# A change to a kernel

A Trainium2 kernel in raw Bass. Each change is traced through the code before it is run; then its result is given, and at the end why.

## The inputs

From the reference program:

~~~python
kernel_name = 'mk_sandwich_d1_jaxref_r4_3aec03'
~~~

The reference program's inputs, by name, type and shape:

~~~text
L0_attn_x: float32 [8, 512, 512]
L0_attn_W_DKV: float32 [512, 128]
L0_attn_b_DKV: float32 [128]
L0_attn_W_DQ: float32 [512, 128]
L0_attn_b_DQ: float32 [128]
L0_attn_W_UK: float32 [128, 512]
L0_attn_b_UK: float32 [512]
L0_attn_W_UV: float32 [128, 512]
L0_attn_b_UV: float32 [512]
L0_attn_W_UQ: float32 [128, 512]
L0_attn_b_UQ: float32 [512]
L0_attn_W_KR: float32 [512, 32]
L0_attn_b_KR: float32 [32]
L0_attn_W_QR: float32 [512, 32]
L0_attn_b_QR: float32 [32]
L0_attn_W_O: float32 [512, 512]
L0_attn_b_O: float32 [512]
L0_ffn_router_weight: float32 [16, 512]
L0_ffn_e_bias: float32 [16]
L0_ffn_w_up: float32 [16, 512, 256]
L0_ffn_w_down: float32 [16, 256, 512]
L0_ffn_shared_up: float32 [512, 1024]
L0_ffn_shared_down: float32 [1024, 512]
~~~

## The kernel

This version passes the check below. Parts that the changes do not touch are left out, as marked.

~~~python
from contextlib import ExitStack
import concourse.bass as bass
from concourse import mybir
F32 = mybir.dt.float32
F32R = mybir.dt.float32r
I32 = mybir.dt.int32
ALU = mybir.AluOpType
ACT = mybir.ActivationFunctionType
AX = mybir.AxisListType
P = 128
D = 512
B = 8
S = 512
T = B * S
NT = T // P
H = 16
HD = 32
LAT = 128
E = 16
FI = 256
SI = 1024
NTILE = (2 * T - E) // P + E
NROW = NTILE * P
EPS = 1e-5
SCALE = 1.0 / (HD ** 0.5)
class Plan:
    ENGINES = ("tensor", "vector", "scalar", "gpsimd", "sync")
    def __init__(self, new_sem):
        self.new_sem = new_sem
        self.queue = {e: [] for e in self.ENGINES}
        self.sem = {e: new_sem("s_" + e) for e in self.ENGINES}
        self.count = {e: 0 for e in self.ENGINES}
        self.dma_sem = {}
        self.dma_count = {}
        self.at = {}
    def op(self, engine, fn, waits=(), done=None):
        self.queue[engine].append((fn, tuple(waits), done is not None and (self.sem[engine], 1)))
        if done is not None:
            self.count[engine] += 1
            self.at[done] = (self.sem[engine], self.count[engine])
    def dma(self, engine, sem, copies, waits=(), done=None):
        if sem not in self.dma_sem:
            self.dma_sem[sem] = self.new_sem("d_" + sem)
            self.dma_count[sem] = 0
        for n, fn in enumerate(copies):
            self.queue[engine].append((fn, tuple(waits) if n == 0 else (), (self.dma_sem[sem], 16)))
            self.dma_count[sem] += 16
        if done is not None:
            self.at[done] = (self.dma_sem[sem], self.dma_count[sem])
    def last(self, name):
        out = []
        for e in ("tensor", "vector", "scalar", "gpsimd"):
            if self.count[e]:
                self.at[f"{name} {e}"] = (self.sem[e], self.count[e])
                out.append(f"{name} {e}")
        for s, c in self.dma_count.items():
            self.at[f"{name} {s}"] = (self.dma_sem[s], c)
            out.append(f"{name} {s}")
        return out
    def run(self, engine, eng):
        reached = {}
        for fn, waits, inc in self.queue[engine]:
            for w in waits:
                if w is None:
                    continue
# ... lines 66 to 73 left out
    def __init__(self, n):
        self.n, self.k, self.held = n, 0, [None] * n
    def next(self, reader):
        i = self.k % self.n
        self.k += 1
        before, self.held[i] = self.held[i], reader
        return i, before
class Carve:
    def __init__(self, room):
        self.room, self.at = room, 0
    def __call__(self, shape, dtype=F32):
# ... lines 85 to 96 left out
def placer(nc, stack, tag):
    n = [0]
    def place(shape, dtype=F32):
        n[0] += 1
        return stack.enter_context(nc.sbuf_tensor(f"{tag}{n[0]}", shape, dtype))[:]
    return place
def variance(pl, tag, mv, w, waits):
    pl.op("vector", lambda e: e.tensor_scalar(w[:, 0, :], mv[:, :, 1], EPS, None, ALU.add), waits, f"{tag} ve")
def root(pl, tag, w):
    pl.op("scalar", lambda e: e.activation(w[:, 1, :], w[:, 0, :], ACT.Sqrt), [f"{tag} ve"], f"{tag} sq")
def inverse_root(pl, tag, w):
    ve, s0, r0, t, r = (w[:, i, :] for i in range(5))
    pl.op("vector", lambda e: e.reciprocal(r0, s0), [f"{tag} sq"], f"{tag} r0")
    pl.op("vector", lambda e: e.tensor_tensor(t, r0, r0, ALU.mult), [f"{tag} r0"], f"{tag} t1")
    pl.op("vector", lambda e: e.tensor_tensor(t, t, ve, ALU.mult), [f"{tag} t1"], f"{tag} t2")
    pl.op("vector", lambda e: e.tensor_scalar(t, t, -0.5, 1.5, ALU.mult, ALU.add), [f"{tag} t2"], f"{tag} t3")
    pl.op("vector", lambda e: e.tensor_tensor(r, r0, t, ALU.mult), [f"{tag} t3"], f"{tag} rstd")
def quick_root(pl, tag, w, steps):
    ve, t, r = w[:, 0, :], w[:, 1, :], w[:, 4, :]
    if 0 in steps:
# ... lines 117 to 124 left out
def offset(pl, tag, mv, w):
    pl.op("vector", lambda e: e.scalar_tensor_tensor(out=w[:, 3, :], in0=mv[:, :, 0], scalar=-1.0, in1=w[:, 4, :],
                                                     op0=ALU.mult, op1=ALU.mult), [f"{tag} rstd"], f"{tag} off")
def nested(pl, waits, engines):
    for n in engines:
        pl.queue[n].append((lambda e: e.nop(), tuple(waits), False))
def loader(pl):
    def raw(a):
        return a.bitcast(F32) if a.dtype == F32R else a
    def load(eng, sem, pairs, done, waits=()):
        pl.dma(eng, sem, [lambda e, o=o, i=i: e.dma_start(raw(o), raw(i)) for o, i in pairs], waits, done)
    return load
def program(nc, ins, out):
    x_d = ins["L0_attn_x"].rearrange("b (t p) d -> b p t d", p=P)
    out_d = out.rearrange("b s d -> (b s) d")
    dram = lambda n, shape: nc.dram_tensor(n, shape, F32).ap()
    x1_d, h_d, sh_d = (dram(n, [T, D]) for n in ("x1_scratch", "h_scratch", "sh_scratch"))
# ... lines 142 to 144 left out
    with ExitStack() as ctx:
        pl = Plan(lambda name: ctx.enter_context(nc.semaphore(name)))
        sb = lambda n, s: ctx.enter_context(nc.sbuf_tensor(n, s, F32))
        ident = sb("ident", [P, P])
        lg = sb("lg", [P, NT, E])
        banks = [ctx.enter_context(nc.psum_tensor(f"bank{i}", [P, S], F32)) for i in range(8)]
# ... lines 151 to 163 left out
        def _(e):
            pl.run("tensor", e)
        @block.vector
        def _(e):
            pl.run("vector", e)
        @block.scalar
        def _(e):
            pl.run("scalar", e)
        @block.gpsimd
        def _(e):
            pl.run("gpsimd", e)
        @block.sync
        def _(e):
            pl.run("sync", e)
def attention(pl, ins, tile, ahead, banks, ident, lg, x_d, x1_d, h_d, hT_d, kq_d):
    NG = 4
    NU = B * NG
    NP = 8
    RS = 3
# ... lines 183 to 185 left out
    KR = tile([P, 2, 4, S], F32R)
    pt = tile([P, NP, S])
    QR = tile([P, 2, 2, S], F32R)
# ... lines 189 to 220 left out
    mx = tile([P, 4, 4])
# ... lines 222 to 225 left out
    SC, MX, MS, CT = banks[0:2], banks[2:5], banks[5:7], banks[7]
    ms, mxr, scr, ptr = Ring(2), Ring(3), Ring(2), Ring(NP)
    load = loader(pl)
# ... lines 229 to 247 left out
    def front_load(b):
        if b < B:
            load("sync", "x", [(xt[:], x_d[b])], f"x {b}", [f"xT {b - 1}"])
    def front_norm(b):
        t = f"n{b}"
        def stat(half):
            for i in (2 * half, 2 * half + 1):
                pl.op("vector", lambda e, i=i: e.bn_stats(stats[:, i, :], xt[:, i, :]), [f"x {b} {i}" if b == 0 else f"x {b}"],
                      f"{t} st{i}")
            for i in (2 * half, 2 * half + 1):
                pl.op("vector", lambda e, i=i: e.bn_aggr(mv[:, i, :], stats[:, i, :]), [f"{t} st{i}"], f"{t} mv{i}")
            if half:
                variance(pl, t, mv, rw, [f"{t} mv{i}" for i in range(4)])
        def apply(half):
            for i in (2 * half, 2 * half + 1):
                pl.op("scalar", lambda e, i=i: e.activation(xt[:, i, :], xt[:, i, :], ACT.Identity, bias=rw[:, 3, i:i + 1],
                                                            scale=rw[:, 4, i:i + 1]), [f"{t} off"], f"xn {b} {i}")
        def spread(*steps):
            quick_root(pl, t, rw, steps)
            if 2 in steps:
                offset(pl, t, mv, rw)
        return [lambda: stat(0), lambda: stat(1), lambda: spread(0), lambda: spread(1), lambda: spread(2), lambda: apply(0), lambda: apply(1)]
    def front_transpose(b, k):
        ev = f"xnT {b} {k}"
        m, free = ms.next(ev)
        for i in range(4):
            pl.op("tensor", lambda e, i=i: e.transpose(MS[m][:, i * P:(i + 1) * P], xt[:, i, k * P:(k + 1) * P], ident[:]),
                  [free, f"xn {b} {i}", "ident"], f"xTp {b} {k}" if i == 3 else None)
        if k == 3:
            pl.at[f"xT {b}"] = pl.at[f"xTp {b} 3"]
        pl.op("scalar", lambda e: e.copy(xnT[:, k, :], MS[m][:]), [f"xTp {b} {k}", b and f"r {b - 1}" or None], ev)
# ... lines 279 to 294 left out
        used = [f"stack {NG * (b - 2) + 3}", f"KR {b - 2}"] if b >= 2 else []
# ... lines 296 to 302 left out
    def front_v(b, i):
        ev = f"v {b} {i}"
        m, free = ms.next(ev)
        mm = f"v {b} mm" if i == 3 else f"vm {b} {i}"
        pl.op("tensor", lambda e: e.matmul(MS[m][:], ckv[:, i * P:(i + 1) * P], wuv[:], start=True, stop=True),
              [free, f"ckv {b}", "w2"], mm)
        pl.op("scalar", lambda e: e.copy(v[:, b % 2, i, :], MS[m][:]),
              [mm] + ([f"pv {NG * (b - 2) + 3} 3"] if b >= 2 else []), ev)
# ... lines 311 to 335 left out
    def top(u, j, i):
        z = u % RS
        m, free = mxr.next(f"mx {u} {j} {i}")
        pl.op("tensor", lambda e: e.matmul(MX[m][:], Qc[:, z, j, i * P:(i + 1) * P], Kc[:, z, j, :], start=True, stop=True),
              [free, f"stack {u}"], f"mxm {u} {j} {i}")
        pl.op("vector", lambda e: e.tensor_reduce(mx[:, i, j:j + 1], MX[m][:], AX.X, ALU.max),
              [f"mxm {u} {j} {i}", u and f"mtp {u - 1}" or None], f"mx {u} {j} {i}")
    def top_rows(u):
        b = u // NG
        m, free = ms.next(f"m {u}")
        for i in range(4):
            pl.op("tensor", lambda e, i=i: e.transpose(MS[m][0:4, i * P:(i + 1) * P], mx[:, i, :], ident[:]),
                  [free, f"mx {u} 3 3"], f"mtp {u}" if i == 3 else None)
        pl.op("scalar", lambda e: e.mul(QR[64:68, b % 2, u % 2, :], MS[m][0:4, :], -1.0),
              [f"mtp {u}", u >= 2 and f"sc {u - 2} 3 3" or None], f"m {u}")
# ... lines 351 to 354 left out
        last = f"sc {u} {i} {j}"
# ... lines 356 to 359 left out
        p, used = ptr.next((f"pv {u} {i}", f"ac {u} {max(i, 1)} {j}"))
# ... lines 361 to 368 left out
    def values(u, i):
        b, g = u // NG, u % NG
        for j in range(4):
            h = 4 * g + j
            p = held[u, i, j]
            pl.op("tensor", lambda e, p=p, j=j, h=h: e.matmul(CT[HD * j:HD * j + HD, :], v[:, b % 2, i, h * HD:h * HD + HD],
                                                              pt[:, p, :], start=i == 0, stop=i == 3),
                  [f"ex {u} {i} {j}", f"v {b} {i}", u and f"ctxc {u - 1}" or None], f"pv {u} {i}" if j == 3 else None)
    def normalise(u):
        b, g = u // NG, u % NG
        def total():
            m, free = ms.next(f"rd {u}")
            for j in range(4):
                pl.op("tensor", lambda e, j=j: e.matmul(MS[m][HD * j:HD * j + HD, :], ones[:], acc[:, j, :], start=True, stop=True),
                      [free, f"ac {u} 3 {j}", "ones"], f"den {u}" if j == 3 else None)
            pl.op("scalar", lambda e: e.copy(rden, MS[m][:]), [f"den {u}", u and f"cx {u - 1}" or None], f"rd {u}")
        def part(n):
            cut = slice(n * P, (n + 1) * P)
            pl.op("vector", lambda e: e.reciprocal(rden[:, cut], rden[:, cut]), [f"rd {u}"], f"rden {u} {n}")
            if n == 3:
                pl.op("gpsimd", lambda e: e.tensor_tensor(ctxT[:, g, :], ctxT[:, g, :], rden, ALU.mult),
                      [f"ctxc {u}", f"rden {u} {n}"], f"cx {u}")
        return [total] + [lambda n=n: part(n) for n in range(4)]
    def keep(u):
        b, g = u // NG, u % NG
        pl.op("scalar", lambda e: e.copy(ctxT[:, g, :], CT[:]), [f"pv {u} 3", b and f"o {b - 1}" or None], f"ctxc {u}")
# ... lines 395 to 397 left out
        mm = f"o {b}" if i == 3 else f"om {b} {i}"
# ... lines 399 to 406 left out
    def again(b):
        old = [f"x1s {b - 1}", f"h {b - 1} 3"] if b else ["KR sel 1"]
        load("sync", "x2", [(xb[:], x_d[b])], f"x2 {b}", old)
    def norm(b, part):
# ... lines 411 to 419 left out
        def apply(half):
# ... lines 421 to 431 left out
            if half and part:
                load("sync", "h2s", [(hv[b], yb[:])], f"h2s {b}", [f"h {b} 3"])
        def spread(*steps):
            quick_root(pl, f"l{b} {part}", nrw[:, part], steps)
            if 2 in steps:
                offset(pl, f"l{b} {part}", nmv[:, part], nrw[:, part])
# ... lines 438 to 448 left out
    def route(b):
        m, free = ms.next(f"lg {b}")
        for i in range(4):
            for k in range(4):
                pl.op("tensor", lambda e, i=i, k=k: e.matmul(MS[m][:, i * E:(i + 1) * E], hs[:, k, i * P:(i + 1) * P],
                                                             rwT[:, k, :], start=k == 0, stop=k == 3),
                      [free, f"hT {b} {k}", "w3"], f"lgm {b}" if i == 3 and k == 3 else None)
        pl.op("vector", lambda e: e.tensor_copy(lg[:, 4 * b:4 * b + 4, :], MS[m][:, 0:4 * E].rearrange("p (t e) -> p t e", e=E)),
              [f"lgm {b}"], f"lg {b}")
    def after(b):
        return ([lambda i=i: project(b, i) for i in range(4)], norm(b, 0), norm(b, 1),
                [lambda k=k: turn(b, k) for k in range(4)] + [lambda: route(b)])
    def before(b):
        return ([lambda k=k: front_transpose(b, k) for k in range(4)],
                [lambda w=w: front_proj(b, w) for w in ("kv", "q", "r")], [lambda i=i: front_v(b, i) for i in range(4)])
    def mixed(a, b):
        out = []
        for i in range(max(len(a), len(b))):
            out += a[i:i + 1] + b[i:i + 1]
        return out
# ... lines 469 to 494 left out
    for u in range(NU):
# ... lines 496 to 501 left out
        if g < 3:
            other = before(b + 1)[g] if b + 1 < B else []
        else:
            other = front_norm(b + 2) if b + 2 < B else []
# ... lines 506 to 510 left out
        for step in range(16):
            i, j = divmod(step, 4)
            scores(u, i, j)
            while nt < len(tops) and nt < (step + 1) * 4 // 3 + 1:
                top(u + 1, *tops[nt])
                nt += 1
# ... lines 517 to 521 left out
            if step == 14 and tops:
                top_rows(u + 1)
            while nf < len(fill) and step and nf * 15 < len(fill) * step:
                fill[nf]()
                nf += 1
    values(NU - 1, 3)
    keep(NU - 1)
    again(B - 1)
    return normalise(NU - 1) + sum(after(B - 1), [])
WEIGHTS = 4 * FI + 2 * D
PLACES = [(e_ + 7) % E for e_ in range(E)]
def ffn_room(tile):
# ... lines 534 to 536 left out
    aT = tile([P, 8, S])
    ar = tile([P, 2, S])
    so = tile([P, 2, D])
    w = tile([P, E, WEIGHTS])
    te = tile([1, NTILE + 1], I32)
    sl1 = tile([P, NT], I32)
    sl2 = tile([P, NT], I32)
# ... lines 544 to 546 left out
    row = tile([P, P])
    slots = [(tile([P, NT]), tile([P, NT])) for _ in range(2)]
    idx = tile([P, NTILE], I32)
    return su, hT, sd, aT, ar, so, w, te, sl1, sl2, g1, g2, tok, row, slots, idx
def split_room(tile, R=8):
    sul = tile([P, 4, SI], F32R)
# ... lines 553 to 555 left out
    aTh = tile([P, 8, S], F32R)
    ar = tile([P, 2, S])
    sq = tile([P, 2, S])
    suh = tile([P, 4, SI], F32R)
    sdh = tile([P, 8, D], F32R)
# ... lines 561 to 565 left out
    rw = tile([P, R, 5, 1])
    return (sul, raw, hTh, sdl, aTh, ar, sq, suh, sdh, hTl, aTl), (ya, yc, x1, sh, stats, mv, rw)
def second_room(tile):
    tile([P, 9 * 4 * S])
    return tile([P, 4, SI]), tile([P, 8, D])
def first_loads(pl, ins, su, raw, hT_d):
    load = loader(pl)
    return {
        4 * B - 3: lambda: load("sync", "su", [(su, ins["L0_ffn_shared_up"].rearrange("(k p) n -> p k n", p=P))], "su",
                                [f"r {B - 1}", f"xT {B - 1}"]),
        4 * B - 2: lambda: load("sync", "hT0", [(raw, hT_d[0])], "hT2 0", [f"pv {4 * B - 5} 3", "hTs 0"]),
    }
def shared_expert(pl, load, ins, first, su, sd, parts, second, UP, DN, hT_d):
    sul, raw, hTh, sdl, aTh, ar, sq, suh, sdh, hTl, aTl = parts
    su2, sd2 = second
    LAST = NTILE - 1
    upr, dnr, arr = Ring(2), Ring(2), Ring(2)
    begun = [f"sc {4 * B - 1} 3 3", f"pv {4 * B - 1} 3", f"stack {4 * B - 1}", f"kq {4 * B - 1}", f"ac {4 * B - 1} 3 3",
             f"ex {4 * B - 1} 3 3", f"mx {4 * B - 1} 3 3"]
    passed = [f"ed {LAST}", f"ear {LAST}", f"yo {LAST}", f"yps {LAST - 1}", f"yps {LAST}"]
    word = ("high", "low")
    suv = ins["L0_ffn_shared_up"].rearrange("(k p) n -> p k n", p=P)
    sdv = ins["L0_ffn_shared_down"].rearrange("(k p) n -> p k n", p=P)
    since = lambda b: begun if b == 0 else passed if b == first else []
    def split(name, high, low, whole, waits):
        pl.op("scalar", lambda e: e.copy(high, whole), waits, f"{name} high")
        pl.op("vector", lambda e: e.tensor_tensor(low, whole, high, ALU.subtract), [f"{name} high"], f"{name} low")
    def split_h(b):
        for k in range(4):
            split(f"h{b} {k}", hTh[:, k, :], hTl[:, k, :], raw[:, k, :], [f"hT2 {b}", b and f"up {b - 1} 7" or None] + since(b))
        if b + 1 < B:
            load("sync", "hT0", [(raw, hT_d[b + 1])], f"hT2 {b + 1}", [f"h{b} {k} low" for k in range(4)] + [f"hTs {b + 1}"])
    def split_up(i):
        cut = slice(i * P, (i + 1) * P)
        split(f"su {i}", suh[:, :, cut], sul[:, :, cut], su[:, :, cut], ["su"] + begun)
    def split_down(k):
        split(f"sd {k}", sdh[:, k, :], sdl[:, k, :], sd[:, k, :], ["sd"] + begun)
    def reload():
        for n in range(4):
            cut = slice(2 * n * P, 2 * (n + 1) * P)
            load("sync", f"su2{n}", [(su2[:, :, cut], suv[:, :, cut])], f"su2 {n}", passed)
        load("sync", "sd2", [(sd2, sdv)], "sd2", passed)
    def round_up(i):
        cut = slice(i * P, (i + 1) * P)
        pl.op("scalar", lambda e: e.copy(suh[:, :, cut], su2[:, :, cut]), [f"su2 {i // 2}"], f"su2 {i} high")
    def round_down(k):
        pl.op("scalar", lambda e: e.copy(sdh[:, k, :], sd2[:, k, :]), ["sd2"], f"sd2 {k} high")
    def products(bank, left, right, waits, done, turn):
        pairs = sorted([(a, c, k) for a, c in ((0, 0), (0, 1), (1, 0)) for k in range(len(left))], key=turn)
        total = len(pairs)
        for n, (a, c, k) in enumerate(pairs):
            pl.op("tensor", lambda e, a=a, c=c, k=k, n=n: e.matmul(bank[:], left[k][a], right[k][c], start=n == 0, stop=n == total - 1),
                  waits(a, c, k), done if n == total - 1 else None)
    def run(b, step, take):
        ups, downs = (split_up, split_down) if b == 0 else (round_up, round_down)
        fresh = b in (0, first)
        part = lambda w, i, a: f"{w}2 {i} high" if b >= first and a == 0 else f"{w} {i} {word[a]}"
        if fresh:
            ups(0)
            split_h(b)
        for i in range(8):
            if fresh and i + 1 < 8:
                ups(i + 1)
            m, free = upr.next(f"ar {b} {i}")
            cut = slice(i * P, (i + 1) * P)
            products(UP[m], [(suh[:, k, cut], sul[:, k, cut]) for k in range(4)], [(hTh[:, k, :], hTl[:, k, :]) for k in range(4)],
                     lambda a, c, k: [free, part("su", i, a), f"h{b} {k} {word[c]}"] + since(b),
                     f"up {b} {i}", lambda x: x[0] == 0 if b == first else 0)
            r, used = arr.next(f"sq {b} {i}")
            pl.op("scalar", lambda e, m=m, r=r: e.activation(ar[:, r, :], UP[m][:], ACT.Relu), [f"up {b} {i}", used] + since(b), f"ar {b} {i}")
            old = [f"dn {b - 1} 3"] if b else []
            q = i % 2
            if i >= 2:
                last = f"aT{b} {i - 2} low"
            else:
                last = f"sos {b - 1} {i + 2}" if 0 < b <= first else f"aT{b - 1} {i + 6} low" if b else None
            pl.op("scalar", lambda e, r=r, i=i: e.activation(aTh[:, i, :], ar[:, r, :], ACT.Square), [f"ar {b} {i}"] + old + since(b),
                  f"aT{b} {i} high")
            pl.op("scalar", lambda e, r=r, q=q: e.activation(sq[:, q, :], ar[:, r, :], ACT.Square), [f"ar {b} {i}", last] + since(b),
                  f"sq {b} {i}")
            pl.op("vector", lambda e, q=q, i=i: e.tensor_tensor(aTl[:, i, :], sq[:, q, :], aTh[:, i, :], ALU.subtract),
                  [f"sq {b} {i}", f"aT{b} {i} high"] + old, f"aT{b} {i} low")
            if fresh and i >= 2:
                downs(i - 2)
            step(i)
        if fresh:
            downs(6)
            downs(7)
        if b + 1 < B and b + 1 != first:
            split_h(b + 1)
        for i in range(4):
            m, free = dnr.next(f"so {b} {i}")
            cut = slice(i * P, (i + 1) * P)
            products(DN[m], [(aTh[:, k, cut], aTl[:, k, cut]) for k in range(8)], [(sdh[:, k, :], sdl[:, k, :]) for k in range(8)],
                     lambda a, c, k: [free, f"aT{b} {k} {word[a]}", part("sd", k, c)], f"dn {b} {i}", lambda x: x[2])
            step(8 + i)
            take(b, i, DN[m])
    return run, reload
def feed_forward(pl, ins, room, parts, sums, second, banks, ident, lg, tail, out_d, x1_d, h_d, hT_d, sh_d, yp_d):
    FIRST = 4
    su, hT, sd, aT, ar, so, w, te, sl1, sl2, g1, g2, tok, row, slots, idx = room
    sq = parts[6]
    UP, DN, TR, T2 = banks[0:2], banks[2:4], (banks[4], banks[7]), banks[5:7]
    load = loader(pl)
    shv = sh_d.rearrange("(t p) d -> t p d", p=P)
    ypv = yp_d.rearrange("(t p) d -> t p d", p=P)
    over = [f"lg {B - 1}", f"x1s {B - 1}", f"h2s {B - 1}", f"hTs {B - 1}"]
    shared, reload = shared_expert(pl, load, ins, FIRST, su, sd, parts, second, UP, DN, hT_d)
    def store(b, i, bank):
        r = i % 2
        pl.op("scalar", lambda e: e.copy(sq[:, r, :], bank[:]),
              [f"dn {b} {i}", f"aT{b} {6 + r} low" if i < 2 else f"sos {b} {i - 2}"], f"so {b} {i}")
        load("sync", f"sos{r}", [(shv[4 * b + i], sq[:, r, :])], f"sos {b} {i}", [f"so {b} {i}"])
    def weights(engine, name, first, last, waits):
        load(engine, name, [pair for e_ in range(first, last) for pair in (
            (w[:, PLACES[e_], 0:4 * FI].rearrange("p (k n) -> p k n", n=FI), ins["L0_ffn_w_up"][e_].rearrange("(k p) n -> p k n", p=P)),
            (w[:, PLACES[e_], 4 * FI:].rearrange("p (k n) -> p k n", n=D), ins["L0_ffn_w_down"][e_].rearrange("(k p) n -> p k n", p=P)))],
            name, waits)
    load("sync", "sd", [(sd[:], ins["L0_ffn_shared_down"].rearrange("(k p) n -> p k n", p=P))], "sd", [f"sc {4 * B - 1} 3 3"])
    for f in tail[0:5]:
        f()
    early, late = choose(pl, ins, w[:, PLACES[4]:, :].rearrange("p e n -> p (e n)"), load, lg, TR, te, sl1, sl2, slots, g1, g2, over)
    def prepare():
        weights("sync", "ew0", 0, 4, over)
        load("sync", "tok", [(tok, ins["c_tok"]), (row, ins["c_row"].partition_broadcast(P))], "tok", over)
        early()
    space = w[:, PLACES[7]:, :].rearrange("p e n -> p (e n)")
    width = P + NTILE
    deep = 14
    made = []
    def spread(n):
        t, c = divmod(n, 2)
        q, r = slots[c]
        at = n % deep * width
        lhs, rhs = space[:, at:at + P], space[:, at + P:at + width]
        used = f"inv {n - deep}" if n >= deep else None
        pl.op("vector", lambda e: e.tensor_scalar(lhs, row, r[:, t:t + 1], None, ALU.is_equal), ["slots", "tok", used], f"one {n}")
        pl.op("vector", lambda e: e.tensor_scalar(rhs, row[:, 0:NTILE], q[:, t:t + 1], tok[:, t:t + 1], ALU.is_equal, ALU.mult),
              ["slots", "tok", used], f"two {n}")
        made.append(lambda: pl.op("tensor", lambda e: e.matmul(T2[0][:, 0:NTILE], lhs, rhs, start=n == 0, stop=n == 2 * NT - 1),
                                  [f"one {n}", f"two {n}"] + over, f"inv {n}"))
    def invert(first, last):
        for f in made:
            f()
        made.clear()
        for n in range(first, min(last, 2 * NT)):
            spread(n)
    pause = [lambda: None]
    beside = (tail[5:] + [prepare] + pause * 4 + [lambda: (late(), weights("gpsimd", "ew1", 4, 7, ["slots"]))] + pause * 5
              + [lambda n=n: invert(n, n + deep // 2) for n in range(0, 2 * NT + deep // 2, deep // 2)]
              + [lambda: (pl.op("vector", lambda e: e.tensor_copy(idx, T2[0][:, 0:NTILE]), [f"inv {2 * NT - 1}"], "idx"),
                          weights("gpsimd", "ew2", 7, 9, [f"inv {2 * NT - 1}"]))])
    def step(n):
        for _ in range(2 if len(beside) > 24 else 1):
            if beside:
                beside.pop(0)()
    for b in range(FIRST):
        shared(b, step, store)
    while beside:
        beside.pop(0)()
    b = FIRST - 1
    weights("sync", "ew3", 9, 11, [f"up {b} 7"])
    weights("sync", "ew4", 11, 13, [f"dn {b} 3"])
    weights("sync", "ew5", 13, 16, [f"dn {b} 3"])
    group = [0] * 4 + [1] * 3 + [2] * 2 + [3] * 2 + [4] * 2 + [5] * 3
    experts(pl, ident, load, h_d, idx, ypv, w, te, TR, T2, UP, DN, hT[:, 1], aT, ar, so,
            ["idx", f"up {b} 7"], [f"sq {b} 7", f"dn {b} 3", f"so {b} 3", f"sos {b} 2", f"sos {b} 3"],
            lambda i: [f"ew{n}" for n in range(group[min(i, E - 1)] + 1)])
    reload()
    combine(pl, load, shared, FIRST, sums, shv, x1_d, yp_d, out_d, sl1, sl2, g1, g2)
def choose(pl, ins, room, load, lg, TR, te, sl1, sl2, slots, g1, g2, over):
    n = [0]
    prev = list(over)
    def vec(fn, waits=(), done=None):
        name = done or f"choose {n[0]}"
        n[0] += 1
        pl.op("vector", fn, prev + list(waits), name)
        prev[:] = [name]
    room = Carve(room)
    tile = lambda name, shape, rows=P: room([rows] + shape)
    sc, s, msk, eq, oh1, oh2, A, cum, cu2, tmp = (tile(f"b{i}", [NT, E]) for i in range(10))
    tot = tile("tot", [NT, E])
    gs = tile("gs", [NT, 4])
    gm = tile("gm", [NT, 4])
    p4 = [tile(f"p4{i}", [NT * 4, 2]) for i in range(2)]
    q4 = [tile(f"q4{i}", [NT * 4]) for i in range(3)]
    mx = tile("mx", [NT])
    den = tile("den", [NT])
    whole = tile("whole", [NT]).bitcast(I32)
# ... lines 755 to 758 left out
    k128 = tile("k128", [NT])
    tid = tile("tid", [NTILE + 1])
    big = tile("big", [E * NT])
    tbig = tile("tbig", [NTILE + 1, E], 1)
    eb = tile("eb", [E])
    tri = tile("tri", [P])
    onesf = tile("onesf", [P])
    tef = tile("tef", [NTILE + 1], 1)
    tec = tile("tec", [NTILE + 1], 1)
    ntv = tile("ntv", [E])
    shp = [P, NT, E]
    flat = lambda a: a[:].rearrange("p t e -> p (t e)")
    def early():
        pl.op("gpsimd", lambda e: e.memset(onesf[:], 1.0), over, "onesf")
        load("sync", "cc", [(eb[:], ins["L0_ffn_e_bias"].partition_broadcast(P)), (tri[:], ins["c_tri"]),
                            (cst[:], ins["c_desc"].partition_broadcast(P)),
                            (low[:], ins["c_low"].rearrange("a b -> (a b)").partition_broadcast(P).rearrange("p (a b) -> p a b", b=4)),
                            (upp[:], ins["c_upp"].rearrange("a b -> (a b)").partition_broadcast(P).rearrange("p (a b) -> p a b", b=4)),
                            (k128[:], ins["c_k128"].partition_broadcast(P)),
                            (tid[:], ins["c_tid"].partition_broadcast(P))], "cc", over)
        pl.op("scalar", lambda e: e.activation(sc[:], lg[:], ACT.Sigmoid), prev, "sig")
        vec(lambda e: e.tensor_tensor(s[:], sc[:], eb[:].unsqueeze(1).broadcast_to(shp), ALU.add), ["sig", "cc"])
        pr = s[:].rearrange("p t (g h c) -> p (t g) h c", g=4, c=2)
        vec(lambda e: e.tensor_tensor(p4[0][:], pr[:, :, :, 0], pr[:, :, :, 1], ALU.max))
        vec(lambda e: e.tensor_tensor(p4[1][:], pr[:, :, :, 0], pr[:, :, :, 1], ALU.min))
        vec(lambda e: e.tensor_tensor(q4[0][:], p4[0][:, :, 0], p4[0][:, :, 1], ALU.max))
        vec(lambda e: e.tensor_tensor(q4[1][:], p4[0][:, :, 0], p4[0][:, :, 1], ALU.min))
        vec(lambda e: e.tensor_tensor(q4[2][:], p4[1][:, :, 0], p4[1][:, :, 1], ALU.max))
        vec(lambda e: e.tensor_tensor(q4[1][:], q4[1][:], q4[2][:], ALU.max))
        vec(lambda e: e.tensor_tensor(gs[:].rearrange("p t g -> p (t g)"), q4[0][:], q4[1][:], ALU.add))
        s44 = [P, NT, 4, 4]
        t4 = tmp[:].rearrange("p t (i j) -> p t i j", j=4)
        e4 = eq[:].rearrange("p t (i j) -> p t i j", j=4)
        gi = gs[:].unsqueeze(3).broadcast_to(s44)
        gj = gs[:].unsqueeze(2).broadcast_to(s44)
        vec(lambda e: e.tensor_tensor(t4, gj, gi, ALU.is_gt))
        vec(lambda e: e.tensor_tensor(e4, gj, gi, ALU.is_ge))
        vec(lambda e: e.tensor_tensor(t4, t4, upp[:].unsqueeze(1).broadcast_to(s44), ALU.mult))
        vec(lambda e: e.tensor_tensor(e4, e4, low[:].unsqueeze(1).broadcast_to(s44), ALU.mult))
        vec(lambda e: e.tensor_tensor(t4, t4, e4, ALU.add))
        vec(lambda e: e.tensor_reduce(gm[:], t4, AX.X, ALU.add))
        vec(lambda e: e.tensor_scalar(gm[:], gm[:], 1.5, None, ALU.is_lt))
        vec(lambda e: e.tensor_tensor(msk[:].rearrange("p t (g c) -> p t g c", c=4), s[:].rearrange("p t (g c) -> p t g c", c=4),
                                      gm[:].unsqueeze(3).broadcast_to(s44), ALU.mult))
        for oh, g in ((oh1, g1), (oh2, g2)):
            vec(lambda e: e.tensor_reduce(mx[:], msk[:], AX.X, ALU.max))
            vec(lambda e: e.tensor_tensor(eq[:], msk[:], mx[:].unsqueeze(2).broadcast_to(shp), ALU.is_equal))
            vec(lambda e: e.tensor_tensor(eq[:], eq[:], cst[:].unsqueeze(1).broadcast_to(shp), ALU.mult))
            vec(lambda e: e.tensor_reduce(mx[:], eq[:], AX.X, ALU.max))
            vec(lambda e, oh=oh: e.tensor_tensor(oh[:], eq[:], mx[:].unsqueeze(2).broadcast_to(shp), ALU.is_equal))
            vec(lambda e, oh=oh: e.tensor_tensor(tmp[:], oh[:], sc[:], ALU.mult))
            vec(lambda e, g=g: e.tensor_reduce(g[:], tmp[:], AX.X, ALU.add))
            if oh is oh1:
                vec(lambda e: e.scalar_tensor_tensor(out=msk[:], in0=oh1[:], scalar=-3.0e38, in1=msk[:], op0=ALU.mult, op1=ALU.add))
        vec(lambda e: e.tensor_tensor(den[:], g1[:], g2[:], ALU.add))
        vec(lambda e: e.tensor_scalar(den[:], den[:], 1e-20, None, ALU.add))
        vec(lambda e: e.reciprocal(den[:], den[:]))
        vec(lambda e: e.tensor_tensor(g1[:], g1[:], den[:], ALU.mult))
        vec(lambda e: e.tensor_tensor(g2[:], g2[:], den[:], ALU.mult), done="weights")
        vec(lambda e: e.tensor_tensor(A[:], oh1[:], oh2[:], ALU.add), done="A")
    def late():
        m0, m1 = 0, 1
        pl.op("tensor", lambda e: e.matmul(TR[m0][:], tri[:], flat(A), start=True, stop=True), ["A", "cc", f"ctxc {4 * B - 1}", f"mx {4 * B - 1} 3 3"], "prefix mm")
        pl.op("tensor", lambda e: e.matmul(TR[m1][:], onesf[:], flat(A), start=True, stop=True), ["A", "onesf"], "total mm")
        vec(lambda e: e.tensor_copy(flat(tot), TR[m1][:]), ["total mm"], "total")
        a, c = cum, cu2
        vec(lambda e: e.tensor_copy(flat(cum), flat(tot)))
        for sh in (1, 2, 4, 8, 16):
            vec(lambda e, a=a, c=c, sh=sh: e.tensor_tensor(c[:, sh:, :], a[:, sh:, :], a[:, :NT - sh, :], ALU.add))
            vec(lambda e, a=a, c=c, sh=sh: e.tensor_copy(c[:, :sh, :], a[:, :sh, :]))
            a, c = c, a
        bv = big[:].rearrange("p (e k) -> p e k", k=NT)
        vec(lambda e: e.tensor_tensor(bv, a[:, NT - 1, :].unsqueeze(2).broadcast_to([P, E, NT]),
                                      k128[:].unsqueeze(1).broadcast_to([P, E, NT]), ALU.is_gt))
        x, y = 0, 1
        vec(lambda e: e.tensor_reduce(ntv[:], bv, AX.X, ALU.add))
        vec(lambda e: e.tensor_scalar(ntv[:], ntv[:], 1.0, None, ALU.max))
        vec(lambda e: e.tensor_copy(nte[:, 0, :], ntv[:]))
        for sh in (1, 2, 4, 8):
            vec(lambda e, x=x, y=y, sh=sh: e.tensor_tensor(nte[:, y, sh:], nte[:, x, sh:], nte[:, x, :E - sh], ALU.add))
            vec(lambda e, x=x, y=y, sh=sh: e.tensor_copy(nte[:, y, :sh], nte[:, x, :sh]))
            x, y = y, x
        s1 = [1, NTILE + 1, E]
        vec(lambda e: e.tensor_tensor(tbig[:], nte[0:1, x, :].unsqueeze(1).broadcast_to(s1),
                                      tid[0:1, :].unsqueeze(2).broadcast_to(s1), ALU.is_le))
        vec(lambda e: e.tensor_reduce(tef[:], tbig[:], AX.X, ALU.add))
        vec(lambda e: e.tensor_scalar(tef[:], tef[:], float(E - 1), float(PLACES[0]), ALU.min, ALU.add))
        vec(lambda e: e.tensor_scalar(tec[:], tef[:], float(E), float(-E), ALU.is_ge, ALU.mult))
        vec(lambda e: e.tensor_tensor(tef[:], tef[:], tec[:], ALU.add))
        vec(lambda e: e.tensor_scalar(tef[:], tef[:], float(WEIGHTS), None, ALU.mult))
        vec(lambda e: e.tensor_copy(te[:], tef[:]), done="te")
        vec(lambda e: e.tensor_tensor(nte[:, y, :], nte[:, x, :], ntv[:], ALU.subtract))
        vec(lambda e: e.tensor_scalar(nte[:, y, :], nte[:, y, :], float(P), None, ALU.mult))
        vec(lambda e: e.tensor_tensor(flat(a), flat(a), flat(tot), ALU.subtract))
        vec(lambda e: e.tensor_tensor(a[:], a[:], nte[:, y, :].unsqueeze(1).broadcast_to(shp), ALU.add))
        vec(lambda e: e.tensor_tensor(flat(a), flat(a), TR[m0][:], ALU.add), ["prefix mm"], "prefix")
        for oh, sl, nm in ((oh1, sl1, "sl1"), (oh2, sl2, "sl2")):
            vec(lambda e, oh=oh: e.tensor_tensor(tmp[:], oh[:], a[:], ALU.mult))
            vec(lambda e: e.tensor_reduce(mx[:], tmp[:], AX.X, ALU.add))
            vec(lambda e, sl=sl: e.tensor_copy(sl[:], mx[:]), done=nm)
        for (q, r), sl in zip(slots, (sl1, sl2)):
            vec(lambda e, sl=sl: e.tensor_copy(mx[:], sl[:]))
            vec(lambda e: e.tensor_scalar(den[:], mx[:], 1.0 / P, 0.5 / P - 0.5, ALU.mult, ALU.add))
            vec(lambda e: e.tensor_copy(whole[:], den[:]))
            vec(lambda e, q=q: e.tensor_copy(q, whole[:]))
            vec(lambda e, q=q, r=r: e.scalar_tensor_tensor(out=r, in0=q, scalar=-float(P), in1=mx[:], op0=ALU.mult, op1=ALU.add))
            vec(lambda e, r=r: e.tensor_scalar(den[:], r, float(P), None, ALU.is_ge))
            vec(lambda e, r=r: e.tensor_scalar(mx[:], r, 0.0, None, ALU.is_lt))
            vec(lambda e: e.tensor_tensor(den[:], den[:], mx[:], ALU.subtract))
            vec(lambda e, q=q: e.tensor_tensor(q, q, den[:], ALU.add))
            vec(lambda e, r=r: e.scalar_tensor_tensor(out=r, in0=den[:], scalar=-float(P), in1=r, op0=ALU.mult, op1=ALU.add))
        pl.at["slots"] = pl.at[prev[0]]
    return early, late
def experts(pl, ident, load, h_d, idx, ypv, w, te, TR, T2, UP, DN, ht, room, ar, yo, start, before, loaded):
    htr, yor = Ring(4), Ring(2)
    hTt = room[:, 3:5, :]
    aT = room[:, 5, :].rearrange("p (z f) -> p z f", z=2)
    av = ar[:, :, FI:]
    ar = ar[:, :, 0:FI]
    hbuf = {}
    def fetch(i):
        k, used = htr.next(f"eT {i}")
        hbuf[i] = k
        pl.dma("gpsimd", f"ht{k}", [
            lambda e: e.indirect_dma_start(ht[:, k, :], None, h_d, bass.IndirectOffsetOnAxis(idx[:, i:i + 1], 0))],
            [used] + (start if i < 4 else []), f"ht {i}")
    for i in range(4):
        fetch(i)
    w = w.rearrange("p e n -> p (e n)")
    reg = {}
    def turn(i):
        z = i % 2
        for k in range(4):
            pl.op("tensor", lambda e, k=k: e.transpose(TR[z][:, k * P:(k + 1) * P], ht[:, hbuf[i], k * P:(k + 1) * P], ident[:]),
                  [f"ht {i}", f"hTt {i - 2}" if i >= 2 else "prefix"], f"eT {i}" if k == 3 else None)
        pl.op("scalar", lambda e: e.copy(hTt[:, z, :], TR[z][:]), [f"eT {i}"] + ([f"eu {i - 2}"] if i >= 2 else before), f"hTt {i}")
        if i + 4 < NTILE:
            fetch(i + 4)
    def up(i):
        z = i % 2
        def go(e, k):
            if k == 0:
                reg[i] = e.value_load(te[0:1, i:i + 1], min_val=0, max_val=(E - 1) * WEIGHTS)
            return e.matmul(UP[z][:, 0:FI], hTt[:, z, k * P:(k + 1) * P], w[:, bass.ds(reg[i] + k * FI, FI)],
                            start=k == 0, stop=k == 3)
        for k in range(4):
            pl.op("tensor", lambda e, k=k: go(e, k), [f"hTt {i}", "te"] + loaded(i) + ([f"ear {i - 2}"] if i >= 2 else before),
                  f"eu {i}" if k == 3 else None)
        pl.op("scalar", lambda e: e.activation(ar[:, z, :], UP[z][:, 0:FI], ACT.Relu), [f"eu {i}", f"eav {i - 2}" if i >= 2 else None],
              f"ear {i}")
        pl.op("vector", lambda e: e.tensor_tensor(av[:, z, :], ar[:, z, :], ar[:, z, :], ALU.mult),
              [f"ear {i}", f"eT2 {i - 2}" if i >= 2 else None], f"eav {i}")
    def turn2(i):
        z = i % 2
        for k in range(2):
            pl.op("tensor", lambda e, k=k: e.transpose(T2[z][:, k * P:(k + 1) * P], av[:, z, k * P:(k + 1) * P], ident[:]),
                  [f"eav {i}", f"eaT {i - 2}" if i >= 2 else "idx"], f"eT2 {i}" if k == 1 else None)
        pl.op("vector", lambda e: e.tensor_copy(aT[:, z, :], T2[z][:, 0:FI]), [f"eT2 {i}", f"ed {i - 2}" if i >= 2 else None], f"eaT {i}")
    def down(i):
        z = i % 2
        for k in range(2):
            pl.op("tensor", lambda e, k=k: e.matmul(DN[z][:], aT[:, z, k * P:(k + 1) * P], w[:, bass.ds(reg[i] + 4 * FI + k * D, D)],
                                                    start=k == 0, stop=k == 1),
                  [f"eaT {i}", f"yo {i - 2}" if i >= 2 else None], f"ed {i}" if k == 1 else None)
        r, used = yor.next(f"yps {i}")
        pl.op("scalar", lambda e: e.copy(yo[:, r, :], DN[z][:]), [f"ed {i}", used] + (before if i < 2 else []), f"yo {i}")
        load("sync", f"yps{r}", [(ypv[i], yo[:, r, :])], f"yps {i}", [f"yo {i}"])
    for i in range(NTILE + 3):
        if i < NTILE:
            turn(i)
        if 0 <= i - 1 < NTILE:
            up(i - 1)
        if 0 <= i - 2 < NTILE:
            turn2(i - 2)
        if 0 <= i - 3 < NTILE:
            down(i - 3)
def combine(pl, load, shared, first, sums, shv, x1_d, yp_d, out_d, sl1, sl2, g1, g2):
    R = 8
    LAST = NTILE - 1
    over = [f"ed {LAST}", f"yps {LAST - 1}", f"yps {LAST}"]
    ya, yc, x1, sh, stats, mv, rw = sums
    x1v = x1_d.rearrange("(t p) d -> t p d", p=P)
    outv = out_d.rearrange("(t p) d -> t p d", p=P)
    early = 4 * first
    cuts = [early * n // (B - first) for n in range(B - first + 1)]
    before = {b: list(range(cuts[b - first], cuts[b - first + 1])) for b in range(first, B)}
    order = []
    for b in range(first, B):
        order += before[b] + list(range(4 * b, 4 * b + 4))
    place = {t: n for n, t in enumerate(order)}
    def gather(n):
        if n >= NT:
            return
        t, z = order[n], n % R
        old = over + ([f"cs {order[n - R]}"] if n >= R else [])
        for w, sl in ((ya, sl1), (yc, sl2)):
            pl.dma("gpsimd", f"cg{z}", [lambda e, w=w, sl=sl: e.indirect_dma_start(
                w[:, z, :], None, yp_d, bass.IndirectOffsetOnAxis(sl[:, t:t + 1], 0))], old, f"cg {t}")
        load("sync", f"cx{z}", [(x1[:, z, :], x1v[t])], f"cxl {t}", old)
        if t < early:
            load("sync", f"csh{z}", [(sh[:, z, :], shv[t])], f"csh {t}", old)
    def add(t, base, ready):
        z = place[t] % R
        for w, g, src, wait, name in ((ya, g1, base, [ready, f"cg {t}"], f"cf {t}"), (yc, g2, sh[:, z, :], [f"cf {t}"], f"cf2 {t}")):
            old = [f"cs {order[place[t] - R]}"] if place[t] >= R else over
            pl.op("vector", lambda e, w=w, g=g, src=src: e.scalar_tensor_tensor(
                out=sh[:, z, :], in0=w[:, z, :], scalar=g[:, t:t + 1], in1=src, op0=ALU.mult, op1=ALU.add), wait + old, name)
        pl.op("vector", lambda e: e.bn_stats(stats[:, z, :], sh[:, z, :]), [f"cf2 {t}"], f"cst {t}")
        pl.op("vector", lambda e: e.bn_aggr(mv[:, z, 0, :], stats[:, z, :]), [f"cst {t}"], f"cmv {t}")
        variance(pl, f"c{t}", mv[:, z], rw[:, z], [f"cmv {t}"])
    def scale(t):
        z = place[t] % R
        root(pl, f"c{t}", rw[:, z])
        inverse_root(pl, f"c{t}", rw[:, z])
        offset(pl, f"c{t}", mv[:, z], rw[:, z])
    def finish(t):
        z = place[t] % R
        pl.op("scalar", lambda e: e.activation(sh[:, z, :], sh[:, z, :], ACT.Identity, bias=rw[:, z, 3, 0:1], scale=rw[:, z, 4, 0:1]),
              [f"c{t} off"], f"cn {t}")
        pl.op("vector", lambda e: e.tensor_tensor(x1[:, z, :], x1[:, z, :], sh[:, z, :], ALU.add),
              [f"cn {t}", f"cxl {t}"], f"co {t}")
        load("sync", f"cs{z}", [(outv[t], x1[:, z, :])], f"cs {t}", [f"co {t}"])
        gather(place[t] + R)
    added, scaled = [], []
    def settle():
        for t in scaled:
            finish(t)
        scaled[:] = added
        for t in added:
            scale(t)
        added.clear()
    side = []
    def step(n):
        settle()
        if n < 8 and n % 2 and side:
            t = side.pop(0)
            add(t, sh[:, place[t] % R, :], f"csh {t}")
            added.append(t)
    def take(b, i, bank):
        t = 4 * b + i
        z = place[t] % R
        pl.op("scalar", lambda e: e.copy(sh[:, z, :], bank[:]),
              [f"dn {b} {i}"] + ([f"cs {order[place[t] - R]}"] if place[t] >= R else over), f"so {b} {i}")
        add(t, sh[:, z, :], f"so {b} {i}")
        added.append(t)
    for n in range(R):
        gather(n)
    for b in range(first, B):
        side += before[b]
        shared(b, step, take)
    settle()
    settle()
_INS = ["L0_attn_x", "L0_attn_W_DKV", "L0_attn_b_DKV", "L0_attn_W_DQ", "L0_attn_b_DQ", "L0_attn_W_UK", "L0_attn_b_UK",
        "L0_attn_W_UV", "L0_attn_b_UV", "L0_attn_W_UQ", "L0_attn_b_UQ", "L0_attn_W_KR", "L0_attn_b_KR", "L0_attn_W_QR",
        "L0_attn_b_QR", "L0_attn_W_O", "L0_attn_b_O", "L0_ffn_e_bias", "L0_ffn_w_up",
        "L0_ffn_w_down", "L0_ffn_shared_up", "L0_ffn_shared_down"]
def _constants():
# ... lines 1016 to 1036 left out
def kernel(**inputs):
# ... lines 1038 to 1047 left out
    for n, a in given.items():
        arrays[f"in_{n}"] = a
        aps[n] = nc.dram_tensor(f"in_{n}", a.shape, mybir.dt.from_np(a.dtype), kind="ExternalInput").ap()
    out = nc.dram_tensor("out_0", (B, S, D), F32, kind="ExternalOutput").ap()
# ... lines 1052 to 1055 left out
~~~

## The check

Each version is built for the chip and then run in the instruction-level simulator with its race detector on. The run must end, and the outputs must be finite and agree with the reference within bounds. A version can fail by a data race, a semaphore race, a deadlock, NaN or inf, wrong values, a read of memory that it has not written, or a refusal by the build. The simulator fills memory that was never written with NaN and refuses most reads of bytes that still belong to an earlier tile. The race detector takes semaphore waits and drains, with what follows from them, as order. Queue order serves between TensorE's matmuls and transposes, except in the row-tile case below; on another engine it does not order a compute instruction's write after an earlier compute instruction's read, whatever the distance. It also counts as data races, when nothing orders them, two engines on one PSUM bank and 32-partition quadrant, reads included; two matmuls from different row tiles of one tiling mode into one bank and quadrant; and two Pool instructions in which different Q7 cores both read or both write the same 16 partitions, the cores being counted from each operand's start partition. A wait on an engine's compute instruction covers its earlier compute instructions. Most reads of SBUF or PSUM bytes last written under another tensor's name are refused, padding included.

## Change 1, to the kernel above

~~~diff
--- before.py
+++ after.py
@@ -582,7 +582,8 @@
     upr, dnr, arr = Ring(2), Ring(2), Ring(2)
     begun = [f"sc {4 * B - 1} 3 3", f"pv {4 * B - 1} 3", f"stack {4 * B - 1}", f"kq {4 * B - 1}", f"ac {4 * B - 1} 3 3",
              f"ex {4 * B - 1} 3 3", f"mx {4 * B - 1} 3 3"]
-    passed = [f"ed {LAST}", f"ear {LAST}", f"yo {LAST}", f"yps {LAST - 1}", f"yps {LAST}"]
+    passed = [f"ed {LAST}", f"ear {LAST}", f"yo {LAST}"]
+    written = [f"yps {LAST - 1}", f"yps {LAST}"]
     word = ("high", "low")
     suv = ins["L0_ffn_shared_up"].rearrange("(k p) n -> p k n", p=P)
     sdv = ins["L0_ffn_shared_down"].rearrange("(k p) n -> p k n", p=P)
@@ -603,8 +604,8 @@
     def reload():
         for n in range(4):
             cut = slice(2 * n * P, 2 * (n + 1) * P)
-            load("sync", f"su2{n}", [(su2[:, :, cut], suv[:, :, cut])], f"su2 {n}", passed)
-        load("sync", "sd2", [(sd2, sdv)], "sd2", passed)
+            load("sync", f"su2{n}", [(su2[:, :, cut], suv[:, :, cut])], f"su2 {n}", passed[0:1])
+        load("sync", "sd2", [(sd2, sdv)], "sd2", passed[0:1])
     def round_up(i):
         cut = slice(i * P, (i + 1) * P)
         pl.op("scalar", lambda e: e.copy(suh[:, :, cut], su2[:, :, cut]), [f"su2 {i // 2}"], f"su2 {i} high")
@@ -621,8 +622,8 @@
         fresh = b in (0, first)
         part = lambda w, i, a: f"{w}2 {i} high" if b >= first and a == 0 else f"{w} {i} {word[a]}"
         if fresh:
-            ups(0)
-            split_h(b)
+            for f in (lambda: ups(0), lambda: split_h(b))[::1 if b == 0 else -1]:
+                f()
         for i in range(8):
             if fresh and i + 1 < 8:
                 ups(i + 1)
@@ -641,7 +642,7 @@
                 last = f"sos {b - 1} {i + 2}" if 0 < b <= first else f"aT{b - 1} {i + 6} low" if b else None
             pl.op("scalar", lambda e, r=r, i=i: e.activation(aTh[:, i, :], ar[:, r, :], ACT.Square), [f"ar {b} {i}"] + old + since(b),
                   f"aT{b} {i} high")
-            pl.op("scalar", lambda e, r=r, q=q: e.activation(sq[:, q, :], ar[:, r, :], ACT.Square), [f"ar {b} {i}", last] + since(b),
+            pl.op("scalar", lambda e, r=r, q=q: e.activation(sq[:, q, :], ar[:, r, :], ACT.Square), [f"ar {b} {i}", last] + since(b) + (written if b == first else []),
                   f"sq {b} {i}")
             pl.op("vector", lambda e, q=q, i=i: e.tensor_tensor(aTl[:, i, :], sq[:, q, :], aTh[:, i, :], ALU.subtract),
                   [f"sq {b} {i}", f"aT{b} {i} high"] + old, f"aT{b} {i} low")
@@ -688,7 +689,6 @@
     def prepare():
         weights("sync", "ew0", 0, 4, over)
         load("sync", "tok", [(tok, ins["c_tok"]), (row, ins["c_row"].partition_broadcast(P))], "tok", over)
-        early()
     space = w[:, PLACES[7]:, :].rearrange("p e n -> p (e n)")
     width = P + NTILE
     deep = 14
@@ -710,13 +710,16 @@
         made.clear()
         for n in range(first, min(last, 2 * NT)):
             spread(n)
+    def groups(steps, n):
+        return [lambda c=c: [f() for f in steps[c:c + n]] for c in range(0, len(steps), n)]
     pause = [lambda: None]
-    beside = (tail[5:] + [prepare] + pause * 4 + [lambda: (late(), weights("gpsimd", "ew1", 4, 7, ["slots"]))] + pause * 5
+    beside = (tail[5:] + [prepare] + groups(early, 4) + pause + groups(late, 4) + [lambda: weights("gpsimd", "ew1", 4, 7, ["slots"])]
               + [lambda n=n: invert(n, n + deep // 2) for n in range(0, 2 * NT + deep // 2, deep // 2)]
               + [lambda: (pl.op("vector", lambda e: e.tensor_copy(idx, T2[0][:, 0:NTILE]), [f"inv {2 * NT - 1}"], "idx"),
                           weights("gpsimd", "ew2", 7, 9, [f"inv {2 * NT - 1}"]))])
+    busy = len(beside) - len(tail[5:])
     def step(n):
-        for _ in range(2 if len(beside) > 24 else 1):
+        for _ in range(2 if len(beside) > busy else 1):
             if beside:
                 beside.pop(0)()
     for b in range(FIRST):
@@ -729,17 +732,21 @@
     weights("sync", "ew5", 13, 16, [f"dn {b} 3"])
     group = [0] * 4 + [1] * 3 + [2] * 2 + [3] * 2 + [4] * 2 + [5] * 3
     experts(pl, ident, load, h_d, idx, ypv, w, te, TR, T2, UP, DN, hT[:, 1], aT, ar, so,
-            ["idx", f"up {b} 7"], [f"sq {b} 7", f"dn {b} 3", f"so {b} 3", f"sos {b} 2", f"sos {b} 3"],
+            ["idx", f"up {b} 7"], [f"dn {b} 3"], [f"sq {b} 7"], [f"so {b} 3"], [f"sos {b} 2", f"sos {b} 3"],
             lambda i: [f"ew{n}" for n in range(group[min(i, E - 1)] + 1)])
     reload()
     combine(pl, load, shared, FIRST, sums, shv, x1_d, yp_d, out_d, sl1, sl2, g1, g2)
 def choose(pl, ins, room, load, lg, TR, te, sl1, sl2, slots, g1, g2, over):
     n = [0]
     prev = list(over)
+    todo = []
+    def put(engine, fn, waits, done):
+        waits = list(waits)
+        todo.append(lambda: pl.op(engine, fn, waits, done))
     def vec(fn, waits=(), done=None):
         name = done or f"choose {n[0]}"
         n[0] += 1
-        pl.op("vector", fn, prev + list(waits), name)
+        put("vector", fn, prev + list(waits), name)
         prev[:] = [name]
     room = Carve(room)
     tile = lambda name, shape, rows=P: room([rows] + shape)
@@ -769,14 +776,14 @@
     shp = [P, NT, E]
     flat = lambda a: a[:].rearrange("p t e -> p (t e)")
     def early():
-        pl.op("gpsimd", lambda e: e.memset(onesf[:], 1.0), over, "onesf")
-        load("sync", "cc", [(eb[:], ins["L0_ffn_e_bias"].partition_broadcast(P)), (tri[:], ins["c_tri"]),
+        put("gpsimd", lambda e: e.memset(onesf[:], 1.0), over, "onesf")
+        todo.append(lambda: load("sync", "cc", [(eb[:], ins["L0_ffn_e_bias"].partition_broadcast(P)), (tri[:], ins["c_tri"]),
                             (cst[:], ins["c_desc"].partition_broadcast(P)),
                             (low[:], ins["c_low"].rearrange("a b -> (a b)").partition_broadcast(P).rearrange("p (a b) -> p a b", b=4)),
                             (upp[:], ins["c_upp"].rearrange("a b -> (a b)").partition_broadcast(P).rearrange("p (a b) -> p a b", b=4)),
                             (k128[:], ins["c_k128"].partition_broadcast(P)),
-                            (tid[:], ins["c_tid"].partition_broadcast(P))], "cc", over)
-        pl.op("scalar", lambda e: e.activation(sc[:], lg[:], ACT.Sigmoid), prev, "sig")
+                            (tid[:], ins["c_tid"].partition_broadcast(P))], "cc", over))
+        put("scalar", lambda e: e.activation(sc[:], lg[:], ACT.Sigmoid), prev, "sig")
         vec(lambda e: e.tensor_tensor(s[:], sc[:], eb[:].unsqueeze(1).broadcast_to(shp), ALU.add), ["sig", "cc"])
         pr = s[:].rearrange("p t (g h c) -> p (t g) h c", g=4, c=2)
         vec(lambda e: e.tensor_tensor(p4[0][:], pr[:, :, :, 0], pr[:, :, :, 1], ALU.max))
@@ -818,8 +825,8 @@
         vec(lambda e: e.tensor_tensor(A[:], oh1[:], oh2[:], ALU.add), done="A")
     def late():
         m0, m1 = 0, 1
-        pl.op("tensor", lambda e: e.matmul(TR[m0][:], tri[:], flat(A), start=True, stop=True), ["A", "cc", f"ctxc {4 * B - 1}", f"mx {4 * B - 1} 3 3"], "prefix mm")
-        pl.op("tensor", lambda e: e.matmul(TR[m1][:], onesf[:], flat(A), start=True, stop=True), ["A", "onesf"], "total mm")
+        put("tensor", lambda e: e.matmul(TR[m0][:], tri[:], flat(A), start=True, stop=True), ["A", "cc", f"ctxc {4 * B - 1}", f"mx {4 * B - 1} 3 3"], "prefix mm")
+        put("tensor", lambda e: e.matmul(TR[m1][:], onesf[:], flat(A), start=True, stop=True), ["A", "onesf"], "total mm")
         vec(lambda e: e.tensor_copy(flat(tot), TR[m1][:]), ["total mm"], "total")
         a, c = cum, cu2
         vec(lambda e: e.tensor_copy(flat(cum), flat(tot)))
@@ -867,9 +874,13 @@
             vec(lambda e: e.tensor_tensor(den[:], den[:], mx[:], ALU.subtract))
             vec(lambda e, q=q: e.tensor_tensor(q, q, den[:], ALU.add))
             vec(lambda e, r=r: e.scalar_tensor_tensor(out=r, in0=den[:], scalar=-float(P), in1=r, op0=ALU.mult, op1=ALU.add))
-        pl.at["slots"] = pl.at[prev[0]]
-    return early, late
-def experts(pl, ident, load, h_d, idx, ypv, w, te, TR, T2, UP, DN, ht, room, ar, yo, start, before, loaded):
+        todo.append(lambda name=prev[0]: pl.at.update(slots=pl.at[name]))
+    early()
+    first = list(todo)
+    todo.clear()
+    late()
+    return first, todo
+def experts(pl, ident, load, h_d, idx, ypv, w, te, TR, T2, UP, DN, ht, room, ar, yo, start, before_turn, before_up, before_down, before_out, loaded):
     htr, yor = Ring(4), Ring(2)
     hTt = room[:, 3:5, :]
     aT = room[:, 5, :].rearrange("p (z f) -> p z f", z=2)
@@ -891,7 +902,7 @@
         for k in range(4):
             pl.op("tensor", lambda e, k=k: e.transpose(TR[z][:, k * P:(k + 1) * P], ht[:, hbuf[i], k * P:(k + 1) * P], ident[:]),
                   [f"ht {i}", f"hTt {i - 2}" if i >= 2 else "prefix"], f"eT {i}" if k == 3 else None)
-        pl.op("scalar", lambda e: e.copy(hTt[:, z, :], TR[z][:]), [f"eT {i}"] + ([f"eu {i - 2}"] if i >= 2 else before), f"hTt {i}")
+        pl.op("scalar", lambda e: e.copy(hTt[:, z, :], TR[z][:]), [f"eT {i}"] + ([f"eu {i - 2}"] if i >= 2 else before_turn), f"hTt {i}")
         if i + 4 < NTILE:
             fetch(i + 4)
     def up(i):
@@ -902,7 +913,7 @@
             return e.matmul(UP[z][:, 0:FI], hTt[:, z, k * P:(k + 1) * P], w[:, bass.ds(reg[i] + k * FI, FI)],
                             start=k == 0, stop=k == 3)
         for k in range(4):
-            pl.op("tensor", lambda e, k=k: go(e, k), [f"hTt {i}", "te"] + loaded(i) + ([f"ear {i - 2}"] if i >= 2 else before),
+            pl.op("tensor", lambda e, k=k: go(e, k), [f"hTt {i}", "te"] + loaded(i) + ([f"ear {i - 2}"] if i >= 2 else before_up),
                   f"eu {i}" if k == 3 else None)
         pl.op("scalar", lambda e: e.activation(ar[:, z, :], UP[z][:, 0:FI], ACT.Relu), [f"eu {i}", f"eav {i - 2}" if i >= 2 else None],
               f"ear {i}")
@@ -919,9 +930,9 @@
         for k in range(2):
             pl.op("tensor", lambda e, k=k: e.matmul(DN[z][:], aT[:, z, k * P:(k + 1) * P], w[:, bass.ds(reg[i] + 4 * FI + k * D, D)],
                                                     start=k == 0, stop=k == 1),
-                  [f"eaT {i}", f"yo {i - 2}" if i >= 2 else None], f"ed {i}" if k == 1 else None)
+                  [f"eaT {i}"] + ([f"yo {i - 2}"] if i >= 2 else before_down), f"ed {i}" if k == 1 else None)
         r, used = yor.next(f"yps {i}")
-        pl.op("scalar", lambda e: e.copy(yo[:, r, :], DN[z][:]), [f"ed {i}", used] + (before if i < 2 else []), f"yo {i}")
+        pl.op("scalar", lambda e: e.copy(yo[:, r, :], DN[z][:]), [f"ed {i}", used] + (before_out if i < 2 else []), f"yo {i}")
         load("sync", f"yps{r}", [(ypv[i], yo[:, r, :])], f"yps {i}", [f"yo {i}"])
     for i in range(NTILE + 3):
         if i < NTILE:
~~~

### Trace

1. Hunks in order.
   - `passed` loses the two `yps` names, which move to `written`.
   - `reload` waits only on `passed[0:1]`, that is `ed 78` (NTILE = 8176//128 + 16 = 79, LAST = 78).
   - `run` swaps `ups(0)` and `split_h(b)` at b = 4.
   - The `sq` activation gets `written` at b = 4.
   - `prepare` no longer calls `early()`. `early` and `late` become lists of closures in groups of four, inside `beside`. The threshold 24 becomes `busy`.
   - `experts` has `before` split over hTt (`dn 3 3`), UP (`sq 3 7`), DN (`so 3 3`) and yo (`sos 3 2`, `sos 3 3`).
   - `choose` records through `put`.

2. Layout, from printed shapes. `second_room` skips 9*4*512 floats = 73728 bytes. Printed split parts up to `sq` are 16K (sul), 16K (aTh), 4K (ar) and 4K (sq), plus left-out raw, hTh and sdl. With 8K, 8K and 16K for those, the sum is 72K = 73728, which matches the skip. The waits of `ew3` (`up 3 7`), `ew4` and `ew5` (`dn 3 3`) agree: suh lies on places 0-1, sdh on 2-3, hTl and aTl on 4-6. The left-out lines of the rooms are not proof, but both constants fit: expert `aT`/`ar`/`so` share bytes with aTh/ar/sq, and su2/sd2 lie on `w` places 0-3.

3. Deferred closures. Is a wait list changed later by `prev[:] = [name]`? `put` does `waits = list(waits)` at once, and `prev + list(waits)` is a fresh list; the `sig` op gets a copy of `over`. Do the late-bound names `a`, `x`, `y` differ? The instruction lambdas already ran only in `pl.run`, after `late()` had returned, so they see the same final values. Closed.

4. Is `first` emptied by `todo.clear()`? `first = list(todo)` copies it, then `late()` refills `todo`, which is returned. `groups` slices with `c=c`. The last recorded item does `pl.at.update(slots=pl.at[name])` after the op that registers `name`; `prev[0]` is bound by default argument. Waits on `slots` are stored as names and sought when the plan is run. Closed.

5. Counts. Early: onesf, cc, sig and vector ops 1+2+5+8+15+5+1 = 37, so 40 items and 10 groups. Late: 2+2+10+4+8+7+5+6+20+1 = 65 items and 17 groups, the last holding only the `slots` update. Invert: range(0, 71, 7) gives 11. So `busy` = 1+10+1+17+1+11+1 = 42. `tail[5:]` goes two per step until it is gone. Whatever remains after 48 steps is drained by `while beside`, before `experts` is called. So `idx`, `inv 63` and `ew2` enter the queues before they are waited on by experts.

6. Can a queue head wait on something queued behind it? Order in `beside`: tail, prepare, early, late, ew1, invert. `over` names come from the tail, popped first. `prefix mm` needs `A`, `cc` from early. `spread(n)` needs `inv n-14`: for n = 14, inv 0 was flushed at the invert(7) call. The n = 70 call flushes the matmuls of spread 63, then `idx`. Every wait names an earlier-recorded operation, so the order of recording is a valid execution order and no cycle exists.

7. Does choosing over a longer span collide with shared-expert memory? The choose room starts at PLACES[4] = 11 and runs to place 15; shared parts end at place 6; `ew0` fills 7-10. `spread` writes from place 14, over choose tiles (10*512+512 floats pass into gs at 5632, so later tiles reach place 14). It waits `slots`, the end of the vector chain. That chain includes `total mm` and `prefix mm`, hence the tensor reads of onesf and tri. `ew1` waits `slots` too. Closed.

8. PSUM during the spread-out choose: TR[0] = bank 4 holds the prefix until `prefix`; TR[1] = bank 7 until `total`. Shared uses banks 0-3, invert bank 5. Experts' first transposes wait `prefix`. The tail's ring on banks 5-6 ends with `lg 7` and the copies behind `hTs 7`, both under `over`. Closed.

9. Expert start, one buffer at a time.
   - hTt (aTh rows 3-4), written by scalar: readers are `dn 3 i` matmuls and the vector subtract. `dn 3 3` waits on every `aT3 k low`, so both are covered.
   - UP[0], UP[1]: readers are `ar 3 6` and `ar 3 7` on scalar, both before `sq 3 7`. All k of i = 0, 1 wait on it.
   - `ar` rewritten by Relu on scalar: earlier scalar reads need a wait, not queue order. Relu waits `eu 0`, which waited `sq 3 7`. The vector write of `av` follows `ear 0`.
   - aT row 5, written by vector: eaT 0 ← eT2 0 ← eav ← ear ← eu ← hTt 0 ← `dn 3 3`. Covered.
   - DN[0], DN[1]: readers `so 3 2`, `so 3 3`; `before_down` holds `so 3 3`. A wait covers earlier scalar work.
   - yo on sq: readers are DMAs `sos 3 2` (slot 0) and `sos 3 3` (slot 1), on separate semaphores, both in `before_out`. The Trainium skill's DMA page says completion is known only by the full semaphore count, and both full counts are named. Vector reads of sq precede `dn 3 3`, itself behind `ed 0`.

10. Return to shared at b = 4. Who still reads sq? DMAs `yps 77`, `yps 78`. Their source is yo alone. The first writer of those bytes is the `sq 4 i` activation, which now waits `written` for every i. The other `since(4)` users: hTh replaces ht, and aTh replaces hTt and the expert aT (tensor readers under `ed 78`); hTl and aTl replace w bytes (vector writes wait on a scalar op that waited `ed 78`); ar replaces av (eav 78 and the transposes precede `ed 78`); UP needs `ear 78`, kept; DN needs `yo 78`, kept and inherited through the tensor queue's earlier UP waits.

11. `reload` on `ed 78`: places 0-3 were read only by expert matmuls, tensor work up to `ed 78`, and filled by `ew3`/`ew4`, which those matmuls awaited. No yps source lies there. Each su2{n} and sd2 semaphore is used once. DRAM reads of `yp_d` in `combine` keep their own `over` with both yps names.

12. The swap at b = 4: `split_h(4)` needs `hT2 4`, loaded in `split_h(3)`, and `passed`; `ups(0)` needs `su2 0`, already queued on sync. The first product at b = 4 takes the low part of su (kept since b = 0) and h high, then `su2 0 high`. All are recorded before. hT0's next load waits for the lows of block 4, each behind `hT2 4`, so its semaphore has one load in flight.

13. Weighing: no fault was found. Riskiest is the first `sq 4 i` write over yo while the yps stores drain; it closes by `(written if b == first else [])`. Second is the split `before` list, closed per buffer in step 9. Remaining doubt lies in left-out room lines. The forecast is that the version passes.

Verdict before the run: it passes the check (chance of passing: 93 in 100).

### Result

The version passed the check.

## Why change 1 passed

A near version deadlocked:

~~~text
DeadlockException: Deadlock detected!
simulate(): machine quiescent with 52 timeline(s) still parked — deadlock:
  core 0 I-13395: parked on SemWait { wait: SyncWait { sync_type: semaphore, id: 102, ant_name: Some("s_scalar"), wait_mode: sem_ge_imm, wait_value: Some(936), wait_reg: None }, receive_overhead_ns: 11 }
  core 0 I-17319: parked on SemWait { wait: SyncWait { sync_type: semaphore, id: 101, ant_name: Some("s_vector"), wait_mode: sem_ge_imm, wait_value: Some(1409), wait_reg: None }, receive_overhead_ns: 8 }
[cut]
~~~

From that version to this one:

~~~diff
--- before.py
+++ after.py
@@ -741,6 +741,7 @@
     prev = list(over)
     todo = []
-    def put(*a):
-        todo.append(lambda: pl.op(*a))
+    def put(engine, fn, waits, done):
+        waits = list(waits)
+        todo.append(lambda: pl.op(engine, fn, waits, done))
     def vec(fn, waits=(), done=None):
         name = done or f"choose {n[0]}"
~~~

The easiest break is the deferral in `choose`. `put("scalar", lambda e: e.activation(sc[:], lg[:], ACT.Sigmoid), prev, "sig")` hands over the list `prev` itself, and each later `vec` rewrites that list with `prev[:] = [name]`. The recorded closures are called from `beside` only after `early()` and `late()` have both finished. `waits = list(waits)` in `put` freezes the contents, so `sig` waits on `over`.

The near version's `put(*a)` keeps a reference. When `pl.op` at last takes `tuple(waits)`, `prev` holds the last vector name of `late()`. `sig` on scalar then waits for the end of the vector chain, while the first operation of that chain waits for `["sig", "cc"]`. That is a cycle. The message fits: one timeline is parked on `s_scalar` at 936 and another on `s_vector` at 1409. These are likely the first `s` add and `sig`, though the message names neither.

The `vec` calls were safe in both versions, because `prev + list(waits)` builds a fresh list. Before the change, `pl.op` ran at once and its `tuple(waits)` froze `prev`. The deciding rule, that a list captured by a closure is read when the closure runs, comes from the code. The other new risk, `sq` written over `yo`, is closed by `written`.

The trace in hindsight. Step 3 decided it: it names the copy in `put` and states that `sig` gets the contents of `over`, which is exactly where the near version fails. Step 6 draws the freedom from cycles from the recording order, and that holds only because of step 3. The counts of 40, 65, 11 and 42 come out the same when recounted. Steps 2 and 7 rest partly on left-out room lines, and step 8 on the left-out copies behind `hTs 7`. The pass settles those doubts for the simulator only; a chip run was not made.

To carry over. When immediate recording becomes deferred closures, check every mutable argument that is rewritten in place before the closure runs, above all a wait list passed as itself rather than as a fresh list.
